# A change to a kernel

A Trainium2 kernel in raw Bass. Each change is traced through the code before it is run; then its result is given, and at the end why.

## The inputs

From the reference program:

~~~python
kernel_name = 'mk_xattn_ffn_d4_seqx_r8_f45ad8'
~~~

The reference program's inputs, by name, type and shape:

~~~text
x: float32 [4, 256, 128]
ctx_1024: float32 [4, 256, 128]
_lenS2: int32 [4]
mask_BxS2_bf1: bool [4, 256]
mask_1x1xSxS2_if1: int32 [1, 1, 256, 256]
L0_xattn_W_q: float32 [128, 128]
L0_xattn_W_k: float32 [128, 128]
L0_xattn_W_v: float32 [128, 128]
L0_xattn_W_o: float32 [128, 128]
L0_ffn_shared_w1: float32 [512, 128]
L0_ffn_shared_b1: float32 [512]
L0_ffn_shared_w2: float32 [128, 512]
L0_ffn_shared_b2: float32 [128]
L0_ffn_router_w: float32 [8, 128]
L0_ffn_router_b: float32 [8]
L0_ffn_spec_w1: float32 [8, 512, 128]
L0_ffn_spec_b1: float32 [8, 512]
L0_ffn_spec_w2: float32 [8, 128, 512]
L0_ffn_spec_b2: float32 [8, 128]
L1_xattn_wq: float32 [128, 128, 8]
L1_xattn_wk: float32 [128, 128, 8]
L1_xattn_wv: float32 [128, 128, 8]
L1_xattn_bu: float32 [128, 8]
L1_xattn_bv: float32 [128, 8]
L1_xattn_wo: float32 [128, 8, 128]
L1_xattn_pos_w: float32 [128, 128]
L1_ffn_g1: float32 [128]
L1_ffn_be1: float32 [128]
L1_ffn_mix_w: float32 [128, 128]
L1_ffn_mix_b: float32 [128]
L1_ffn_g2: float32 [128]
L1_ffn_be2: float32 [128]
L1_ffn_router_w: float32 [128, 8]
L1_ffn_w1: float32 [8, 128, 512]
L1_ffn_b1: float32 [8, 512]
L1_ffn_w2: float32 [8, 512, 128]
L1_ffn_b2: float32 [8, 128]
L2_xattn_w_q: float32 [128, 128]
L2_xattn_w_k: float32 [128, 128]
L2_xattn_w_v: float32 [128, 128]
L2_xattn_w_o: float32 [128, 128]
L2_ffn_Wr: float32 [128, 8]
L2_ffn_W1: float32 [8, 128, 512]
L2_ffn_W2: float32 [8, 512, 128]
L3_xattn_Wq: float32 [128, 128]
L3_xattn_bq: float32 [128]
L3_xattn_Wk: float32 [128, 128]
L3_xattn_bk: float32 [128]
L3_xattn_Wv: float32 [128, 128]
L3_xattn_bv: float32 [128]
L3_xattn_Wo: float32 [128, 128]
L3_xattn_bo: float32 [128]
L3_ffn_wr: float32 [128, 8]
L3_ffn_br: float32 [8]
L3_ffn_w1: float32 [8, 128, 512]
L3_ffn_b1: float32 [8, 512]
L3_ffn_w2: float32 [8, 512, 128]
L3_ffn_b2: float32 [8, 128]
~~~

## The kernel

This version passes the check below. Parts that the changes do not touch are left out, as marked.

~~~python
import concourse.bass as bass
from concourse import mybir
from contextlib import ExitStack
B, S, D = 4, 256, 128
TOK = B * S
NT = TOK // 128
F, E = 512, 8
FC = F // 128
H1 = 8
BH1 = B * H1
POS = 128
PAIR = H1 // 2
# ... lines 13 to 21 left out
LAYER_OF = {"a0": 0, "a2": 1, "a3": 2}
PAIRS = ((0, 0), (0, 1), (0, 2), (1, 0), (1, 1), (2, 0))
STACK_ROWS = {"a0": ((0, 0, 6),), "a2": ((0, 0, 4), (64, 4, 6)), "a3": ((0, 0, 4), (64, 4, 6))}
# ... lines 25 to 31 stand in the diff
SHARED = {"f0": 4, "f1": 0, "f2": 0, "f3": 0}
CAP = TOK // 2
MORE = {"f0": 7, "f1": 7, "f2": 7, "f3": 3}
# ... lines 35 to 39 left out
def build(nc, A, out):
# ... lines 41 to 44 left out
    with ctx:
        def sb(name, shape, dt=fp32):
            return ctx.enter_context(nc.sbuf_tensor(name, shape, dt))
        made = {}
        def sem(name):
            if name not in made:
                made[name] = ctx.enter_context(nc.semaphore(name.replace(".", "_")))
# ... lines 52 to 58 stand in the diff
            **dict.fromkeys(("attT", "ate", "out"), lambda k: B)}.items()}
        sorted_blocks = {k: E + MORE[k] for k in MIXTURES}
# ... lines 61 to 87 left out
        def quads_at(key, s):
            starts = [(hf, q, max(hf * all_blocks[key] + SHARED[key] + 4 * q - 1, 0)) for hf in range(2) for q in range(quads[key])]
            starts = [(hf, q, all_blocks[key] + 1 if (key, hf, q) == ("f1", 1, 0) else at_step) for hf, q, at_step in starts]
# ... lines 91 to 101 stand in the diff
        AHEAD = [("AT", 0), ("AT", 1), ("bst", 0), ("AR", 0), ("AR", 1), ("bv", 0), ("bv", 1), ("gT", 0), ("gT", 1),
                 ("CVO", 0), ("CVO", 1)]
# ... lines 104 to 109 left out
        def at(key, name, v):
            base = 0
            for k, total in COUNTS[name]:
                if k == key:
                    assert 0 < v <= total, (key, name, v)
                    return sem(name), base + v
                base += total
            raise KeyError(key)
# ... lines 118 to 123 left out
        def place(name, at_byte, shape, dt=fp32):
            return nc.alloc_sbuf_tensor_at(name, shape, dt, offset=arena + at_byte)
        x = sb("x_res", [128, NT, D])
        xn = place("xn", 0, [128, NT, D])
        xm = sb("xm", [128, NT, D])
        nT = [place("nT0", 4096, [128, TOK]), sb("nT1", [128, TOK])]
# ... lines 130 to 132 left out
        big = sb("big", [128, 18440])
        late = sb("late", [128, 8192])
# ... lines 135 to 138 left out
        half = sb("half", [128, NT])
        stats = sb("stats", [128, NT, 6])
        mv = sb("mv", [128, NT, 2])
        rstd = sb("rstd", [128, NT])
# ... lines 143 to 146 left out
        QKT = sb("QKT", [128, 2 * TOK])
        QT, KT = QKT[:, 0:TOK], QKT[:, TOK:2 * TOK]
        spare = sb("spare", [128, 1536])
# ... lines 150 to 159 left out
        rows = sb("rows", [128, 7, D])
# ... lines 161 to 198 left out
        Va = late[:, 0:4096].rearrange("p (t h w) -> p t h w", t=NT, w=32)
# ... lines 200 to 203 left out
        zrow = sb("zrow", [128, 2 * D])
# ... lines 205 to 209 left out
        before, every = (tables[:, 64 * i:64 * (i + 1)].bitcast(bf16) for i in range(2))
# ... lines 211 to 224 left out
        temps = [Temps(hf) for hf in range(2)]
        def got(key, hf):
# ... lines 227 to 250 stand in the diff
            w = {("f0", 0): KT, ("f0", 1): spare, ("f1", 0): late[:, 6144:7168], ("f2", 0): late[:, 4096:5120],
                 ("f3", 0): late[:, 4096:5120], ("f3", 1): late[:, 5120:6144]}.get((key, hf), xmw)
            return w[:, 0:4 * TOPK[key] * D].rearrange("p (t k d) -> p t k d", t=4, k=TOPK[key])
# ... lines 254 to 257 left out
        scratch = nc.dram_tensor("parts_scratch", [2, len(PAIRS), 128, TOK], bf16, kind="Internal").ap()
        bank = [ctx.enter_context(nc.psum_tensor(f"bank{i}", [128, 512], fp32)) for i in range(8)]
# ... lines 260 to 266 stand in the diff
        NEXT = {"f1": "a2", "f2": "a3"}
        KEYS_STEP = {"f1": 11, "f2": 11}
        AFTER = dict(zip(ORDER, ORDER[1:]))
        BEFORE = dict(zip(ORDER[1:], ORDER))
        def x_ready(eng, key, hf=1):
            n = len(ORDER) if key == "out" else ORDER.index(key)
            if n == 0:
                eng.wait_ge(sem(f"ld.x{hf}"), 16)
            elif ORDER[n - 1] in MIXTURES:
                eng.wait_ge(*at(ORDER[n - 1], "acc", hf + 1))
            elif ORDER[n - 1] == "a1":
                eng.wait_ge(*at("a1", "x", 4 * (hf + 1)))
            else:
                eng.wait_ge(*at(ORDER[n - 1], "x", 2 * (hf + 1)))
        @block.sync
        def _(sp):
# ... lines 283 to 289 left out
            sp.dma_start(leni[:, :], bass.AP(A["lens"].tensor, 0, [[0, 128], [1, B]])).then_inc(sem("ld.lens"), 16)
# ... lines 291 to 294 left out
                     (rows[:, :, :], bass.AP(A["rows"].tensor, 0, [[0, 128], [D, 7], [1, D]])),
# ... lines 296 to 302 left out
            def stack_out(key, side, half=None):
# ... lines 304 to 332 stand in the diff
            def own_in():
                sp.wait_ge(sem("st.own"), 16 * 8)
                sp.wait_ge(sem("c.zero"), 16)
                for j in range(4):
                    sp.dma_start(Ks[MAX_ROW:MAX_ROW + 12, j:16:4, :], own_dram[:, j:j + 1, :].broadcast_to([12, 4, TOK])).then_inc(sem("ld.own"), 16)
            def no_maxima():
                sp.wait_ge(*at("a2", "ST", narrow["a2"]))
                sp.dma_start(big[MAX_ROW:MAX_ROW + 12, 0:8192].rearrange("p (k c) -> p k c", c=2 * D),
                             zrow[MAX_ROW:MAX_ROW + 12, 0:2 * D].unsqueeze(1).broadcast_to([12, 32, 2 * D])).then_inc(sem("ld.nomax"), 16)
            def maxima_to_rows(key, g):
                b, h = divmod(4 * g, NARROW[key][0])
                sp.wait_ge(*at(key, "nte", g + 1))
                sp.dma_start(Qs[MAX_ROW:MAX_ROW + 12, h:h + 4, S * b:S * (b + 1)], nmT[g % 2][0:12, :].unsqueeze(1).broadcast_to([12, 4, S]))\
                  .then_inc(sem(f"nq{g % 2}"), 16)
            stack_out("a0", 1, 0)
# ... lines 348 to 357 stand in the diff
            sp.wait_ge(sem("c.zrow"), 2)
            for hf in range(2):
                sp.dma_start(rows_sorted[hf].rearrange("(p r) c -> p r c", p=128),
                             zrow[:, 0:D].unsqueeze(1).broadcast_to([128, SORTED_ROWS // 128, D])).then_inc(sem(f"cleared{hf}"), 16)
# ... lines 362 to 390 left out
            def rows_in(key, hf):
                if (key, hf) == ("f0", 0):
                    sp.wait_ge(*at("a0", "ST", narrow["a0"]))
                sp.wait_ge(sem(f"sent{hf}"), sent_total(key))
                for q in range(quads[key]):
                    n = quad_blocks(key, q)
                    sp.dma_start(got(key, hf)[:, 512 * q:512 * q + 128 * n].rearrange("p (e c) -> p e c", c=D),
                                 rows_sorted[hf][512 * q:512 * q + 128 * n, :].rearrange("(e r) c -> r e c", r=128))\
                      .then_inc(received(key, hf, q)[0], 16)
# ... lines 400 to 407 left out
            for i in range(8):
                sp.dma_start(own_dram[:, :, 128 * i:128 * (i + 1)], own[0:12, :, :]).then_inc(sem("st.own"), 16)
# ... lines 410 to 423 left out
            sp.wait_ge(*at("f0", "bd", 2 * all_blocks["f0"]))
# ... lines 425 to 428 left out
                    expert("f1", e)
# ... lines 430 to 455 stand in the diff
            rows_in("f2", 0)
# ... lines 457 to 459 left out
            rows_in("f2", 1)
# ... lines 461 to 467 stand in the diff
            rows_in("f3", 0)
# ... lines 469 to 480 left out
        def _(pool):
# ... lines 482 to 509 left out
            def layer_norm_rstd(name):
                ts = slice(tiles_of(name)[0], tiles_of(name)[-1] + 1)
                pool.wait_ge(*at(name, "mv", 1))
                link(pool.tensor_scalar(rstd[:, ts], mv[:, ts, 1], LN_EPS, None, ALU.add))
                pool.tensor_tensor(rstd[:, ts], rstd[:, ts], half[:, ts], ALU.pow).then_inc(sem("rstd"), 1)
                pool.wait_ge(*at(name, "rstd", 1))
            def dispatch_tables():
                pool.wait_ge(*at("a0", "va", 2))
                pool.wait_ge(*at("a0", "qt", 2))
# ... lines 519 to 536 left out
            def fetch_results(key, hf, tiles=range(4)):
                if 0 in tiles:
                    for q in range(quads[key]):
                        pool.wait_ge(*stored(key, hf, q))
                for t in tiles:
                    for k in range(TOPK[key]):
                        pool.indirect_dma_start(gathered(key, hf)[:, t, k, :], None, rows_sorted[hf],
                                                bass.IndirectOffsetOnAxis(idx[:, k, 4 * hf + t:4 * hf + t + 1], 0)).then_inc(sem(f"fetched{4 * hf + t}"), 16)
# ... lines 545 to 553 left out
            def maxima_parts(key, groups):
                for g in groups:
                    pool.wait_ge(*at(key, "nm", 4 * g + 4))
                    if g >= 2:
                        pool.wait_ge(*at(key, "nt", g - 1))
                    f = negmax[:, g % 2]
                    p = nmp[:, g % 2].rearrange("p t (c h) -> p t c h", c=3)
                    link(pool.tensor_copy(p[:, :, 0, :], f))
                    link(pool.tensor_tensor(f, f, p[:, :, 0, :], ALU.subtract))
                    link(pool.tensor_copy(p[:, :, 1, :], f))
                    pool.tensor_tensor(p[:, :, 2, :], f, p[:, :, 1, :], ALU.subtract).then_inc(sem("nmp"), 1)
# ... lines 565 to 570 left out
            for name in norms:
                layer_norm_rstd(name)
                if name == "a0.1":
                    own_rows(own[:, :, :])
# ... lines 575 to 588 stand in the diff
                key = {"f1c": "f1", "f1": ""}.get(key, key)
# ... lines 590 to 609 left out
        def _(dve):
# ... lines 611 to 616 left out
            def norm_stats(key, hf, src):
                n = norms.index(f"{key}.{hf}")
                if n:
                    dve.wait_ge(*at(norms[n - 1], "xn", len(tiles_of(norms[n - 1]))))
                for t in tiles_of(norms[n]):
                    ins = v.bn_stats(stats[:, t, :], src[:, t, :])
                link(ins)
                for t in tiles_of(norms[n]):
                    ins = v.bn_aggr(mv[:, t, :], stats[:, t, :])
                ins.then_inc(sem("mv"), 1)
            def norm_apply(key, hf, src, dst):
                dve.wait_ge(*at(f"{key}.{hf}", "rstd", 1))
                for t in tiles_of(f"{key}.{hf}"):
# ... lines 630 to 640 stand in the diff
            def mask_row():
                dve.wait_ge(sem("ld.lens"), 16)
                dve.wait_ge(sem("c.const"), 2)
                dve.wait_ge(sem("c.rows"), 2)
# ... lines 645 to 657 left out
            v.memset(zrow[:, :], 0.0).then_inc(sem("c.zrow"), 1)
            v.memset(spare[96:128, 0:256].bitcast(bf16), 1.0).then_inc(sem("c.zrow"), 1)
            def split_step(src, cols, i, done, into=parts):
# ... lines 661 to 667 left out
                else:
                    v.tensor_tensor(p2, f, p1, ALU.subtract).then_inc(sem(done), 1)
            def split(src, cols, done, into=parts):
                for i in range(4):
                    split_step(src, cols, i, done, into)
            def keys_parts(key, steps=range(4)):
                n = LAYER_OF[key]
# ... lines 675 to 682 stand in the diff
                if key == "a0":
                    dve.wait_ge(sem("c.Va"), 1)
                Vk = Va[:, :, 0:H, :]
                v.memset(Vk[:, :, :, d:d + 1], 1.0)
                for c in range(2):
# ... lines 688 to 695 left out
                    ins.then_inc(sem("va"), 1)
            def attention(key):
# ... lines 698 to 700 left out
                if key == "a0":
# ... lines 702 to 704 left out
                    dve.wait_ge(*at(key, "kt", 1))
                    split(KT, slice(0, 512), "kp")
                    query_parts(key, 0)
                    dve.wait_ge(*at(key, "kt", 2))
# ... lines 709 to 713 left out
                    values(key)
# ... lines 715 to 721 stand in the diff
                    dve.wait_ge(*at(key, "ot", g + 1))
# ... lines 723 to 742 left out
                for i in range(n + L + 15):
# ... lines 744 to 761 left out
                    b, j = divmod(i - L - 10, H)
# ... lines 763 to 779 stand in the diff
                    if i == 2 * H + L + 12:
                        norm_apply(ffn_key, 0, x, xn)
# ... lines 782 to 789 left out
            def choose(key, hf):
# ... lines 791 to 794 left out
                if key in ("f0", "f3"):
                    r = int(key == "f3")
                    v.tensor_tensor(lgh, src, rb[:, r:r + 1, :].broadcast_to([128, 4, E]), ALU.add).then_inc(sem("lgc"), 1)
# ... lines 798 to 843 left out
            def weights(key, hf):
                ts = slice(4 * hf, 4 * hf + 4)
                dve.wait_ge(*at(key, "ex", hf + 1))
                second = lg[:, ts, :]
                link(v.scalar_tensor_tensor(second, sel[:, ts, :], 1.0, ex[:, ts, :], ALU.is_equal, ALU.mult))
                link(v.tensor_reduce(wts[:, 1, ts], second, AX.X, ALU.add))
                if key == "f1":
                    link(v.tensor_reduce(tsum[:, ts], ex[:, ts, :], AX.X, ALU.add))
                else:
                    link(v.tensor_scalar(tsum[:, ts], wts[:, 1, ts], 1.0, None, ALU.add))
                link(v.reciprocal(wts[:, 0, ts], tsum[:, ts]))
                link(v.tensor_tensor(wts[:, 1, ts], wts[:, 1, ts], wts[:, 0, ts], ALU.mult))
            def combine(key, hf, tiles=range(4)):
                n = sum(TOPK[k] for k in MIXTURES[:MIXTURES.index(key) + 1])
                y = gathered(key, hf)
                if SHARED[key]:
                    dve.wait_ge(*at(key, "bs", hf + 1))
                for k in range(TOPK[key]):
                    for t in (4 * hf + i for i in tiles):
                        if k == 0:
                            dve.wait_ge(sem(f"fetched{t}"), 16 * n)
                        if TOPK[key] == 1:
                            ins = v.tensor_tensor(x[:, t, :], y[:, t - 4 * hf, 0, :], x[:, t, :], ALU.add)
                        else:
                            ins = v.scalar_tensor_tensor(x[:, t, :], y[:, t - 4 * hf, k, :], wts[:, k, t:t + 1], x[:, t, :], ALU.mult, ALU.add)
                    if k < TOPK[key] - 1:
                        link(ins)
                if 3 in tiles:
                    ins.then_inc(sem("acc"), 1)
                else:
                    link(ins)
# ... lines 875 to 915 left out
            def position_scores(t):
                for c in range(2):
# ... lines 918 to 920 left out
                    if c == 0 and t == 3:
                        for q in range(4):
                            dve.wait_ge(*stored("f0", 1, q))
# ... lines 924 to 928 left out
            def mixture(key):
                nb, N = all_blocks[key], 2 * all_blocks[key]
                nxt = AFTER.get(key)
# ... lines 932 to 943 left out
                def finished(n):
                    hf, kind, j = block_of(key, n)
                    k, c, last = group_of(key, n)
# ... lines 947 to 949 left out
                    if kind == "shared":
                        xs = x[:, 4 * hf:4 * hf + 4, :]
                        v.tensor_tensor(xs, xs, bank[k][:, :].rearrange("p (t d) -> p t d", d=D), ALU.add).then_inc(sem("bs"), 1)
# ... lines 953 to 964 left out
                def shared_bias(hf):
                    dve.wait_ge(sem("w.slot8"), 16)
                    dve.wait_ge(*at(f"{key}.{hf}", "xn", 4))
# ... lines 968 to 971 left out
                for s in range(N + 2):
# ... lines 973 to 1007 left out
                    if key in NEXT:
# ... lines 1009 to 1011 left out
                        if s == nb + 8:
                            norm_apply(nxt, 0, x, xn)
# ... lines 1014 to 1025 stand in the diff
                            x_ready(dve, nxt, 0)
                            norm_stats(nxt, 0, x)
# ... lines 1028 to 1092 left out
            def inner_layer(hf, stage):
# ... lines 1094 to 1097 left out
                elif stage == 1:
                    norm_apply("f1", hf, x, xn)
                    dve.wait_ge(*at(f"f1.{hf}", "xn", 4))
                    norm_stats("f1b", hf, xn)
                elif stage == 2:
                    norm_apply("f1b", hf, xn, xm)
                    dve.wait_ge(*at(f"f1b.{hf}", "xn", 4))
# ... lines 1105 to 1116 left out
                elif stage == 4:
                    norm_apply("f1c", hf, xm, xn)
                    dve.wait_ge(*at(f"f1c.{hf}", "xn", 4))
                    link(v.tensor_tensor(xn[:, ts, :], xn[:, ts, :], row(3, 4), ALU.mult))
                    v.tensor_tensor(xn[:, ts, :], xn[:, ts, :], row(4, 4), ALU.add).then_inc(sem("f1.n2"), 1)
# ... lines 1122 to 1129 left out
        def _(act):
# ... lines 1131 to 1135 left out
            def copy_T(key, hf, dst):
                act.wait_ge(*at(f"{key}.{hf}", "tr", 1))
                cols = piece(key, hf)
# ... lines 1139 to 1147 stand in the diff
                    ins = a.activation(qt, src, ACT.Copy, scale=scale)
                ins.then_inc(sem("qt"), 1)
            def exponentials(key, hf):
# ... lines 1151 to 1164 stand in the diff
                        ins = a.activation(kt, bank[M[c]][:, :], ACT.Identity, bias=qkb[:, 1:2])
                    else:
                        ins = a.activation(kt, bank[M[c]][:, :], ACT.Copy)
                    ins.then_inc(sem("kt"), 1)
            def attention(key):
# ... lines 1170 to 1180 stand in the diff
                load_table(key, ACT.Exp)
                late_half = key != "a0"
                if late_half:
                    exponentials(BEFORE[key], 1)
                L = LAG[key]
                def maxima_turned(g):
# ... lines 1187 to 1189 left out
                    a.activation(nmT[g % 2][0:12, :], bank[7][0:12, 0:256], ACT.Copy).then_inc(sem("nte"), 1)
                if late_half:
                    for q in range(quads[BEFORE[key]]):
                        act.wait_ge(*stored(BEFORE[key], 1, q))
                for i in range(n + L + 15):
# ... lines 1195 to 1202 left out
                            .then_inc(sem("e"), 1)
                    g, j = divmod(i - L - 6, 4)
# ... lines 1205 to 1211 stand in the diff
                    b, j = divmod(i - L - 8, H)
                    if j == 0 and 1 <= b <= B:
                        act.wait_ge(*at(key, "attT", b))
# ... lines 1215 to 1223 stand in the diff
                    if i == 2 * H + L + (14 if key == "a0" else 15):
                        copy_T(ffn_key, 0, nT[1])
                    if i == 2 * H + L + 25 and TOPK[ffn_key] == 2:
                        exponentials(ffn_key, 0)
            def clear(dst):
                a.activation(dst, zrow[:, :].unsqueeze(1).broadcast_to(list(dst.shape)), ACT.Copy).then_inc(sem("c.zero"), 1)
            def evacuate_ahead(i):
# ... lines 1231 to 1246 left out
                elif name[0] == "CVO":
                    act.wait_ge(*at("f0", "plan", 2))
# ... lines 1249 to 1251 left out
                else:
                    for q in range(4):
                        act.wait_ge(*stored("f0", 0, q))
                    ins = a.activation(Vp[:, name[1], part], src, ACT.Copy)
                ins.then_inc(sem("a1.wa"), 1)
            def mixture(key):
                nb, N = all_blocks[key], 2 * all_blocks[key]
                func = {"f0": ACT.Gelu_apprx_tanh, "f1": ACT.Silu, "f2": ACT.Relu, "f3": ACT.Gelu}[key]
                nxt = AFTER.get(key)
                load_table(key, func)
                def turned(hf, q):
                    act.wait_ge(*at(key, "bT", hf * quads[key] + q + 1))
                    n = 128 * quad_blocks(key, q)
                    a.activation(got(key, hf)[:, 512 * q:512 * q + n], bank[(hf * quads[key] + q) % 2][:, 0:n], ACT.Copy).then_inc(sem("bx"), 1)
# ... lines 1266 to 1278 left out
                for s in range(N + 2):
# ... lines 1280 to 1296 left out
                    if key == "f0":
# ... lines 1298 to 1300 left out
                        if s == 30:
                            copy_T("a1", 0, nT[0])
# ... lines 1303 to 1311 stand in the diff
                def probabilities(i):
# ... lines 1313 to 1321 left out
                def turned(i):
# ... lines 1323 to 1325 left out
                    a.activation(PTw[i % 2], bank[2 + i % 2][:, :], ACT.Copy).then_inc(sem("a1.pt"), 1)
                def values(i):
                    t, c = divmod(i, 2)
                    act.wait_ge(sem("a1.V"), i + 1)
                    a.activation(Vp[:, TILES_AHEAD + t, 512 * c:512 * (c + 1)], bank[M[c]][:, :], ACT.Copy).then_inc(sem("a1.v"), 1)
# ... lines 1331 to 1358 left out
        def _(pe):
            mm, tr = nc.tensor.matmul, nc.tensor.transpose
            reader = {}
            def take(k):
                if k in reader:
                    pe.wait_ge(*reader.pop(k))
                return bank[k]
            def turn(key, hf, src, ready):
# ... lines 1367 to 1372 left out
                reader[k] = at(f"{key}.{hf}", "nT", 1)
            def turn_norm(key, hf):
# ... lines 1375 to 1384 stand in the diff
                pe.wait_ge(*at(f"{'f1n' if key == 'f1' else key}.{hf}", "nT", 1))
# ... lines 1386 to 1390 left out
                ins.then_inc(sem("lg"), 1)
# ... lines 1392 to 1400 stand in the diff
                    mm(dst[:, :], aw[:, w + 1, :], cT[:, 512 * c:512 * (c + 1)], start=True, stop=True).then_inc(sem("k"), 1)
                    reader[M[c]] = at(key, "kt", c + 1)
# ... lines 1403 to 1413 left out
            def attention(key):
                H, d, _ = NARROW[key]
                G = H // 4
                n = B * H
# ... lines 1418 to 1434 stand in the diff
                    pe.wait_ge(sem("ld.mask"), 16)
                    pe.wait_ge(sem("ld.aw2"), 16)
                else:
# ... lines 1438 to 1440 left out
                    if key == "a3":
# ... lines 1442 to 1453 stand in the diff
                        o = dst[:, 256 * t:256 * (t + 1)]
# ... lines 1455 to 1458 left out
                    ins.then_inc(sem("S"), 1)
# ... lines 1460 to 1467 left out
                def turn_mask():
# ... lines 1469 to 1475 left out
                    reader[7] = (sem("c.maddT"), 1)
# ... lines 1477 to 1493 left out
                def probs_v(g):
                    b, h = divmod(4 * g, H)
                    pe.wait_ge(*at(key, "e", 4 * g + 4))
                    if g == 0:
                        pe.wait_ge(*at(key, "va", 2))
# ... lines 1499 to 1525 left out
                for i in range(n + L + 15):
# ... lines 1527 to 1541 left out
                    if j == 0 and 1 <= b <= B:
                        out_transpose(b - 1)
# ... lines 1544 to 1552 stand in the diff
                        turn_norm(ffn_key, 0)
                    if key != "a0" and i == 2 * H + L + 17:
# ... lines 1555 to 1602 left out
            def position_scores(t):
# ... lines 1604 to 1606 left out
                if t in (0, 4):
                    pe.wait_ge(*at(f"a1.{t // 4}", "nT", 1))
                for c in range(2):
# ... lines 1610 to 1612 left out
                    reader[M[c]] = (sem("a1.r"), 2 * t + c + 1)
            def mixture(key):
                nb, N = all_blocks[key], 2 * all_blocks[key]
                nxt = AFTER.get(key)
# ... lines 1617 to 1627 left out
                def up_block(n):
                    hf, kind, j = block_of(key, n)
                    if kind == "shared":
                        pe.wait_ge(*at(f"{key}.{hf}", "nT", 1))
# ... lines 1632 to 1652 left out
                def down_block(n):
# ... lines 1654 to 1658 left out
                    k, place_, last = group_of(key, n)
# ... lines 1660 to 1669 left out
                for s in range(N + 2):
# ... lines 1671 to 1702 left out
                    if s == ks:
                        keys(nxt)
# ... lines 1705 to 1713 stand in the diff
                elif stage == 1:
                    pe.wait_ge(*at(f"f1.{hf}", "nT", 1))
# ... lines 1716 to 1721 left out
                    reader[k] = (sem("f1.m"), hf + 1)
                else:
                    turn("f1n", hf, xn, lambda t: (sem("f1.n2"), hf + 1))
            def wide_attention():
                def scores(i):
# ... lines 1727 to 1740 left out
                    reader[i % 2] = (sem("a1.nm"), 2 * (i + 1))
                def turned(i):
# ... lines 1743 to 1748 left out
                    reader[2 + i % 2] = (sem("a1.pt"), i + 1)
                def heads_out(i):
# ... lines 1751 to 1766 left out
                    reader[4 + i % 2] = (sem("a1.acc"), i + 1)
                def values(i):
# ... lines 1769 to 1771 left out
                    reader[M[c]] = (sem("a1.v"), i + 1)
# ... lines 1773 to 1798 left out
def kernel(**inputs):
# ... lines 1800 to 1803 left out
    T = lambda a, *p: np.ascontiguousarray(np.transpose(a, p or None))
    cols = lambda a: np.ascontiguousarray(a.reshape(-1, 128).T)
# ... lines 1806 to 1845 left out
~~~

## The check

Each version is built for the chip and then run in the instruction-level simulator with its race detector on. The run must end, and the outputs must be finite and agree with the reference within bounds. A version can fail by a data race, a semaphore race, a deadlock, NaN or inf, wrong values, a read of memory that it has not written, or a refusal by the build. The simulator fills memory that was never written with NaN and refuses most reads of bytes that still belong to an earlier tile.

## Change 1, to the kernel above

~~~diff
--- before.py
+++ after.py
@@ -25,7 +25,7 @@
 RUNS = (((0, 3, 0), (3, 2, 1), (5, 1, 2)), ((0, 3, None), (3, 2, None), (5, 1, 0)))
 MASK_ROW = 96
 MAX_ROW = 80
-SECOND_HALF = {"a2": 15, "a3": 15}
+LATER = {2: 14, 3: 21}
 LAG = {"a0": 8, "a2": 11, "a3": 11}
 MIXTURES = ("f0", "f1", "f2", "f3")
 TOPK = {"f0": 2, "f1": 2, "f2": 2, "f3": 1}
@@ -52,7 +52,7 @@
             return made[name]
         narrow = {k: B * h for k, (h, _, _) in NARROW.items()}
         COUNTS = {n: [("a0", c("a0")), ("a2", c("a2")), ("a3", c("a3"))] for n, c in {
-            **dict.fromkeys(("k", "kt", "v", "va"), lambda k: 2), **dict.fromkeys(("q", "qt", "qp"), lambda k: 2 if k == "a0" else 3), "kp": lambda k: 2 if k == "a0" else 1,
+            **dict.fromkeys(("k", "kt", "v", "va"), lambda k: 2), **dict.fromkeys(("q", "qt", "qp"), lambda k: 2 if k == "a0" else B), "kp": lambda k: 2 if k == "a0" else 1,
             **dict.fromkeys(("S", "nm", "e", "ST", "pv"), lambda k: narrow[k]),
             **dict.fromkeys(("nmp", "nt", "nte", "oe", "ot", "att"), lambda k: narrow[k] // 4),
             **dict.fromkeys(("nq0", "nq1"), lambda k: 2 * narrow[k] if k != "a0" else 0),
@@ -91,11 +91,16 @@
             return [(hf, q) for hf, q, at_step in starts if at_step == s]
         def sent_total(key):
             return 16 * 4 * sum(TOPK[k] for k in MIXTURES[:MIXTURES.index(key) + 1])
+        def tiles_of(name):
+            key, hf = name.split(".")
+            if key in ("a2", "a3"):
+                return range(2 * int(hf), 2 * int(hf) + 2)
+            return range(4 * int(hf), 4 * int(hf) + 4)
         halves = lambda keys: [f"{k}.{hf}" for k in keys for hf in range(2)]
         inner = lambda keys: [f"{k}.{hf}" for hf in range(2) for k in keys]
-        pieces = lambda key: [f"{key}.0", f"{key}.h", f"{key}.1"]
+        pieces = lambda key: [f"{key}.{i}" for i in range(B)]
         norms = halves(("a0", "f0", "a1")) + inner(("f1", "f1b", "f1c")) + pieces("a2") + halves(("f2",)) + pieces("a3") + halves(("f3",))
-        COUNTS |= {"mv": [(k, 1) for k in norms], "rstd": [(k, 1) for k in norms], "xn": [(k, 2 if k[:3] in ("a2.", "a3.") and k[3] != "1" else 4) for k in norms]}
+        COUNTS |= {"mv": [(k, 1) for k in norms], "rstd": [(k, 1) for k in norms], "xn": [(k, len(tiles_of(k))) for k in norms]}
         turns = halves(("a0", "f0", "a1")) + inner(("f1", "f1n")) + pieces("a2") + halves(("f2",)) + pieces("a3") + halves(("f3",))
         COUNTS |= {n: [(k, 1) for k in turns] for n in ("tr", "nT")}
         COUNTS["x"] = [("a0", B), ("a1", NT), ("a2", B), ("a3", B)]
@@ -227,24 +232,19 @@
             if hf:
                 return stage
             return {"f0": big[:, 8192:10240], "f1": late[:, 4096:6144]}.get(key, QKT)
-        def tiles_of(name):
-            key, hf = name.split(".")
-            if key in ("a2", "a3"):
-                return {"0": range(0, 2), "h": range(2, 4), "1": range(4, 8)}[hf]
-            return range(4 * int(hf), 4 * int(hf) + 4)
         def piece(key, hf):
             if hf is None:
                 return slice(0, TOK)
             ts = tiles_of(f"{key}.{hf}")
             return slice(128 * ts[0], 128 * (ts[-1] + 1))
-        def place_of(key, hf):
-            return [f"{key}.0", f"{key}.h", f"{key}.1"].index(f"{key}.{hf}") + 1 if key != "a0" else hf + 1
-        def written(side, half):
-            return sem(("st.wk" if side else "st.wq") + ("all" if half is None else str(half))), 16
-        def writes(key, side, half):
+        def written(key, side, hf):
+            n = LAYER_OF[key]
             if side:
-                return max(LAYER_OF[key], 1)
-            return LAYER_OF[key] + int(half != "h")
+                return sem("st.wk"), 48 * (hf + 1 if n == 0 else n + 2)
+            return sem("st.wq"), 48 * (hf + 1 if n == 0 else 4 * n + hf - 1)
+        def landed(key, hf):
+            n = LAYER_OF[key]
+            return sem(f"st.q{hf % 2}"), 16 if n == 0 else 64 * n - 16 + 32 * (hf // 2)
         def keys_of(key):
             return late[:, 6144:7168] if key == "a3" else KT
         def gathered(key, hf):
@@ -260,7 +260,7 @@
         M = [6, 7]
         PVB = [4, 5]
         def bank_of(name, usual):
-            return 7 if name in ("f1.0", "f1n.0") else M[usual]
+            return {"f1.0": 7, "f1n.0": 7, "a0.0": PVB[1]}.get(name, M[usual])
         block = ctx.enter_context(nc.Block())
         SMALL = 16 * 8
         ORDER = ["a0", "f0", "a1", "f1", "a2", "f2", "a3", "f3"]
@@ -304,29 +304,31 @@
                 cols = piece(key, half)
                 src_parts = parts if side or key != "a0" else parts0
                 if side:
-                    sp.wait_ge(*at(key, "kp", 1 + (half or 0)))
+                    sp.wait_ge(*at(key, "kp", 1 + (half if key == "a0" else 0)))
                     if key == "a3":
                         sp.wait_ge(*at("a2", "ST", narrow["a2"]))
                     elif key == "a2":
                         sp.wait_ge(sem("a1.pv"), UNITS)
                 else:
-                    sp.wait_ge(*at(key, "qp", place_of(key, half)))
+                    sp.wait_ge(*at(key, "qp", half + 1))
                 for first, n, part in RUNS[side]:
                     src = src_parts[:, 0:n, cols] if part is None else \
                         src_parts[:, part:part + 1, cols].broadcast_to([128, n, cols.stop - cols.start])
                     sp.dma_start(scratch[side, first:first + n, :, cols].rearrange("r p t -> p r t"), src)\
-                      .then_inc(*written(side, half))
+                      .then_inc(written(key, side, half)[0], 16)
             def stack_in(key, side, half=None):
                 H, d, _ = NARROW[key]
                 cols = piece(key, half)
+                if side:
+                    cols = slice(512 * half, 512 * (half + 1))
                 dst = (Qs, Ks)[side]
                 if key == "a2":
                     sp.wait_ge(sem("c.zero"), 16)
-                sp.wait_ge(written(side, half)[0], 48 * writes(key, side, half))
+                sp.wait_ge(*written(key, side, half))
                 src = scratch[side].rearrange("r (i h) t -> (r i) h t", h=H)
                 for row, r0, r1 in STACK_ROWS[key]:
                     sp.dma_start(dst[row:row + (r1 - r0) * d, 0:H, cols], src[r0 * d:r1 * d, :, cols])\
-                      .then_inc(sem(("st.kall" if half is None else f"st.k{half}") if side else f"st.q{half}"), 16)
+                      .then_inc(sem(f"st.k{half}") if side else landed(key, half)[0], 16)
             def stack(key, side, half=None):
                 stack_out(key, side, half)
                 stack_in(key, side, half)
@@ -348,10 +350,11 @@
             stack_out("a0", 0, 0)
             stack_in("a0", 1, 0)
             stack_in("a0", 0, 0)
-            stack_out("a0", 1, 1)
             sp.wait_ge(sem("c.maskrow"), 1)
             sp.dma_start(Ks[MASK_ROW:MASK_ROW + 1, 1:8, :], Ks[MASK_ROW:MASK_ROW + 1, 0:1, :].broadcast_to([1, 7, TOK]))\
               .then_inc(sem("ld.mask"), 16)
+            sp.wait_ge(*landed("a0", 0))
+            stack_out("a0", 1, 1)
             stack_out("a0", 0, 1)
             stack_in("a0", 1, 1)
             stack_in("a0", 0, 1)
@@ -430,26 +433,27 @@
             rows_in("f1", 0)
             for q in range(3):
                 y_out("f1", 0, q)
+            rows_in("f1", 1)
             y_out("f1", 0, 3)
-            rows_in("f1", 1)
             stack_out("a2", 1)
             own_in()
-            stack_in("a2", 1)
+            stack_in("a2", 1, 0)
             y_out("f1", 1, 0)
             y_out("f1", 1, 1)
             def attention_transfers(key, before, nxt):
                 stack(key, 0, 0)
                 y_out(before, 1, 2)
-                stack_out(key, 0, "h")
+                stack_out(key, 0, 1)
                 y_out(before, 1, 3)
-                stack_in(key, 0, "h")
+                stack_in(key, 0, 1)
+                stack_in(key, 1, 1)
                 sp.wait_ge(*at(before, "bd", 2 * all_blocks[before]))
                 for g in range(16):
-                    if g == 4:
-                        stack_out(key, 0, 1)
+                    if g in (4, 6):
+                        stack_out(key, 0, g // 2)
                     maxima_to_rows(key, g)
-                    if g == 4:
-                        stack_in(key, 0, 1)
+                    if g in (4, 6):
+                        stack_in(key, 0, g // 2)
                     if 7 <= g < 15:
                         expert(nxt, g - 7)
             attention_transfers("a2", "f1", "f2")
@@ -461,7 +465,7 @@
             y_out("f2", 0, 2)
             stack_out("a3", 1)
             y_out("f2", 0, 3)
-            stack_in("a3", 1)
+            stack_in("a3", 1, 0)
             y_out("f2", 1, 0)
             y_out("f2", 1, 1)
             attention_transfers("a3", "f2", "f3")
@@ -575,14 +579,21 @@
                     maxima_parts("a0", range(4))
                     dispatch_tables()
                     maxima_parts("a0", range(4, 8))
+                if name == "f0.0":
                     wide_tables()
-                if name in ("a2.h", "a3.h"):
-                    for t in range(4):
-                        fetch_results(BEFORE[name[:2]], 1, [t])
-                        if t < 3:
-                            maxima_parts(name[:2], [t])
                 if name in ("a2.1", "a3.1"):
-                    maxima_parts(name[:2], range(3, 13))
+                    maxima_parts(name[:2], [0])
+                    fetch_results(BEFORE[name[:2]], 1, [0])
+                    maxima_parts(name[:2], [1])
+                    fetch_results(BEFORE[name[:2]], 1, [1])
+                    maxima_parts(name[:2], [2])
+                if name in ("a2.2", "a3.2"):
+                    fetch_results(BEFORE[name[:2]], 1, [2])
+                    maxima_parts(name[:2], [3])
+                    fetch_results(BEFORE[name[:2]], 1, [3])
+                    maxima_parts(name[:2], [4])
+                if name in ("a2.3", "a3.3"):
+                    maxima_parts(name[:2], range(5, 13))
                 if name in ("f2.0", "f3.0"):
                     maxima_parts(BEFORE[name[:2]], range(13, 16))
                 key, hf = name.split(".")
@@ -630,11 +641,11 @@
                     v.tensor_scalar(dst[:, t, :], src[:, t, :], mv[:, t, 0:1], rstd[:, t:t + 1],
                                     ALU.subtract, ALU.mult).then_inc(sem("xn"), 1)
             def query_parts(key, hf):
-                dve.wait_ge(*at(key, "qt", place_of(key, hf)))
+                dve.wait_ge(*at(key, "qt", hf + 1))
                 if key == "a0":
                     split(QT, slice(512 * hf, 512 * (hf + 1)), "qp", parts0)
                     return
-                dve.wait_ge(written(1, None)[0], 48 * writes(key, 1, None))
+                dve.wait_ge(*written(key, 1, 1))
                 split(QT, piece(key, hf), "qp")
             def row(i, n=NT):
                 return rows[:, i:i + 1, :].broadcast_to([128, n, D])
@@ -675,8 +686,8 @@
                 for i in steps:
                     if i == 0:
                         dve.wait_ge(*at(key, "kt", 2))
-                        for hf in (0, 1, "h")[:1 + n]:
-                            dve.wait_ge(written(0, hf)[0], 48 * (n if hf != "h" else n - 1))
+                        last = {"a2": ("a0", 1), "a3": ("a2", B - 1)}[key]
+                        dve.wait_ge(*written(last[0], 0, last[1]))
                     split_step(keys_of(key), slice(0, TOK), i, "kp")
             def values(key):
                 H, d, _ = NARROW[key]
@@ -715,7 +726,7 @@
                     query_parts(key, 1)
                     masks()
                 ffn_key = AFTER[key]
-                L, start = LAG[key], SECOND_HALF.get(key)
+                L = LAG[key]
                 def normalise(g):
                     b, j = g // G, g % G
                     src = bank[PVB[g % 2]][:, 256:512].rearrange("p (t h w) -> p t h w", t=2, w=32)
@@ -763,17 +774,16 @@
                     if j == 0 and 1 <= b <= B:
                         residual(b - 1)
                     late_half = key != "a0"
-                    if late_half and i == start - 4:
-                        weights(BEFORE[key], 1)
-                    if late_half and i == start:
-                        combine(BEFORE[key], 1)
-                    if late_half and i == start:
-                        x_ready(dve, key, 1)
-                        norm_stats(key, 1, x)
-                    if late_half and i == start + 1:
-                        norm_apply(key, 1, x, xn)
-                    if late_half and i == start + 5:
-                        query_parts(key, 1)
+                    for hf, start in LATER.items() if late_half else ():
+                        if i == start - 4 and hf == 2:
+                            weights(BEFORE[key], 1)
+                        if i == start:
+                            combine(BEFORE[key], 1, (2 * hf - 4, 2 * hf - 3))
+                            norm_stats(key, hf, x)
+                        if i == start + 1:
+                            norm_apply(key, hf, x, xn)
+                        if i == start + 5:
+                            query_parts(key, hf)
                     if i == 2 * H + L + 11:
                         x_ready(dve, ffn_key, 0)
                         norm_stats(ffn_key, 0, x)
@@ -1014,12 +1024,12 @@
                         if s == nb + 10:
                             combine(key, 0, (2, 3))
                             x_ready(dve, nxt, 0)
-                            norm_stats(nxt, "h", x)
+                            norm_stats(nxt, 1, x)
                         if s == nb + 11:
                             query_parts(nxt, 0)
-                            norm_apply(nxt, "h", x, xn)
+                            norm_apply(nxt, 1, x, xn)
                         if s == nb + 14:
-                            query_parts(nxt, "h")
+                            query_parts(nxt, 1)
                     elif s == nb + 8:
                         combine(key, 0)
                         if nxt:
@@ -1139,9 +1149,9 @@
                 a.activation(dst[:, cols], bank[bank_of(f"{key}.{hf}", 0)][:, 0:cols.stop - cols.start], ACT.Copy).then_inc(sem("nT"), 1)
             def queries(key, hf):
                 scale = NARROW[key][2]
-                act.wait_ge(*at(key, "q", place_of(key, hf)))
+                act.wait_ge(*at(key, "q", hf + 1))
                 cols = piece(key, hf)
-                qt, src = QT[:, cols], bank[M[int(hf != 1)]][:, 0:cols.stop - cols.start]
+                qt, src = QT[:, cols], bank[M[int(key != "a0" and hf < 2 or hf == 0)]][:, 0:cols.stop - cols.start]
                 if key == "a3":
                     ins = a.activation(qt, src, ACT.Identity, bias=qkb[:, 0:1])
                 else:
@@ -1151,14 +1161,13 @@
                 act.wait_ge(*at(key, "d", hf + 1))
                 exh = ex[:, 4 * hf:4 * hf + 4, :]
                 a.activation(exh, exh, ACT.Exp).then_inc(sem("ex"), 1)
-            ones = spare[96:128, 0:256]
+            def fill(dst, src, done):
+                a.activation(dst.rearrange("p (k c) -> p k c", c=2 * D), src.unsqueeze(1).broadcast_to([dst.shape[0], 16, 2 * D]), ACT.Copy)\
+                 .then_inc(sem(done), 1)
             act.wait_ge(sem("c.zrow"), 2)
-            a.activation(big[96:128, 0:4096].rearrange("p (k c) -> p k c", c=2 * D),
-                         ones.unsqueeze(1).broadcast_to([32, 16, 2 * D]), ACT.Copy).then_inc(sem("c.rows"), 1)
-            a.activation(big[96:128, 8192:12288].rearrange("p (k c) -> p k c", c=2 * D),
-                         zrow[96:128, :].unsqueeze(1).broadcast_to([32, 16, 2 * D]), ACT.Copy).then_inc(sem("c.rows"), 1)
-            def project(key):
-                for c in range(2):
+            fill(big[96:128, 0:4096], spare[96:128, 0:256], "c.rows")
+            def project(key, halves_=(0, 1)):
+                for c in halves_:
                     act.wait_ge(*at(key, "k", c + 1))
                     kt = keys_of(key)[:, 512 * c:512 * (c + 1)]
                     if key == "a3":
@@ -1170,11 +1179,12 @@
                 H, d, scale = NARROW[key]
                 n = B * H
                 if key == "a0":
-                    project(key)
+                    project(key, (0,))
                     copy_T(key, 0, nT[0])
                     queries(key, 0)
-                    a.activation(Va[:, :, :, :].rearrange("p t h w -> p (t h w)").rearrange("p (k c) -> p k c", c=2 * D),
-                                 zrow[:, :].unsqueeze(1).broadcast_to([128, 16, 2 * D]), ACT.Copy).then_inc(sem("c.Va"), 1)
+                    project(key, (1,))
+                    fill(big[96:128, 8192:12288], zrow[96:128, :], "c.rows")
+                    fill(late[:, 0:4096], zrow[:, :], "c.Va")
                     copy_T(key, 1, nT[0])
                     queries(key, 1)
                 ffn_key = AFTER[key]
@@ -1205,7 +1215,7 @@
                     if j == 0 and 0 <= g < n // 4:
                         act.wait_ge(*at(key, "pv", 4 * g + 4))
                         if key == "a0" and g == 0:
-                            act.wait_ge(written(0, 1)[0], 48)
+                            act.wait_ge(*written("a0", 0, 1))
                         if g >= 2:
                             act.wait_ge(*at(key, "ot", g - 1))
                         a.activation(Os[g % 2][:, :], bank[PVB[g % 2]][:, 0:256], ACT.Copy).then_inc(sem("oe"), 1)
@@ -1215,9 +1225,10 @@
                         if b >= 3:
                             act.wait_ge(*at(key, "out", b - 2))
                         a.activation(attT[(b - 1) % 2][:, :], bank[6][:, 0:256], ACT.Copy).then_inc(sem("ate"), 1)
-                    if late_half and i == SECOND_HALF[key] + 3:
-                        copy_T(key, 1, nT[0])
-                        queries(key, 1)
+                    for hf, start in LATER.items() if late_half else ():
+                        if i == start + 3:
+                            copy_T(key, hf, nT[0])
+                            queries(key, hf)
                     if key == "a2" and i == 2:
                         act.wait_ge(sem("c.masksT"), 1)
                         a.activation(maddT[:, :, :], bank[7][:, :].rearrange("p (c q) -> p c q", c=2), ACT.Copy).then_inc(sem("c.maddT"), 1)
@@ -1303,9 +1314,9 @@
                     if s == KEYS_STEP.get(key, 99):
                         project(nxt)
                     if key in NEXT and s in (nb + 9, nb + 12):
-                        copy_T(nxt, 0 if s == nb + 9 else "h", nT[0])
+                        copy_T(nxt, int(s != nb + 9), nT[0])
                     if key in NEXT and s in (nb + 10, nb + 13):
-                        queries(nxt, 0 if s == nb + 10 else "h")
+                        queries(nxt, int(s != nb + 10))
             def wide_attention():
                 load_table("a1", ACT.Exp)
                 exponentials("f0", 1)
@@ -1375,10 +1386,10 @@
                 turn(key, hf, xn, lambda t: at(f"{key}.{hf}", "xn", t - tiles_of(f"{key}.{hf}")[0] + 1))
             def queries(key, hf):
                 pe.wait_ge(*at(f"{key}.{hf}", "nT", 1))
-                k, cols = M[int(hf != 1)], piece(key, hf)
+                k, cols = M[int(key != "a0" and hf < 2 or hf == 0)], piece(key, hf)
                 dst = take(k)
                 mm(dst[:, 0:cols.stop - cols.start], aw[:, 4 * LAYER_OF[key], :], nT[0][:, cols], start=True, stop=True).then_inc(sem("q"), 1)
-                reader[k] = at(key, "qt", place_of(key, hf))
+                reader[k] = at(key, "qt", hf + 1)
             def logits(key, hf):
                 nTk = nT[1]
                 pe.wait_ge(sem("ld.small"), SMALL)
@@ -1392,9 +1403,9 @@
                 reader[k] = at(key, "lgc", hf + 1)
             pe.wait_ge(sem("c.const"), 1)
             pe.wait_ge(sem("ld.qk"), 16)
-            def keys(key):
+            def keys(key, halves_=(0, 1)):
                 w = 4 * LAYER_OF[key]
-                for c in range(2):
+                for c in halves_:
                     if key == "a0":
                         pe.wait_ge(sem(f"ld.ctx{c}"), 16)
                     dst = take(M[c])
@@ -1418,17 +1429,15 @@
                 w = 4 * LAYER_OF[key]
                 L = LAG[key]
                 if key == "a0":
-                    keys(key)
+                    keys(key, (0,))
                     turn_norm(key, 0)
                     queries(key, 0)
+                    keys(key, (1,))
                     values(key)
                     turn_norm(key, 1)
                     queries(key, 1)
                 ffn_key = AFTER[key]
-                if key == "a0":
-                    pe.wait_ge(sem("st.k0"), 16)
-                else:
-                    pe.wait_ge(sem("st.kall"), 32 * LAYER_OF[key])
+                pe.wait_ge(sem("st.k0"), 16 + 32 * LAYER_OF[key])
                 if key == "a0":
                     pe.wait_ge(sem("c.rows"), 2)
                     pe.wait_ge(sem("c.own"), 1)
@@ -1442,12 +1451,10 @@
                         pe.wait_ge(sem("ld.nomax"), 16)
                 def scores(i):
                     b, h = divmod(i, H)
-                    if h == 0 and b % 2 == 0:
-                        pe.wait_ge(sem(f"st.q{b // 2}"), 16 + 32 * LAYER_OF[key])
-                    if h == 0 and b == 1 and key != "a0":
-                        pe.wait_ge(sem("st.qh"), 32 * LAYER_OF[key])
-                    if h == 0 and b == 2 and key == "a0":
-                        pe.wait_ge(sem("st.k1"), 16)
+                    if h == 0 and (b % 2 == 0 or key != "a0"):
+                        pe.wait_ge(*landed(key, b // 2 if key == "a0" else b))
+                    if h == 0 and b == 2:
+                        pe.wait_ge(sem("st.k1"), 16 + 32 * LAYER_OF[key])
                     mask = key == "a2" and not mask_on_vector(key, i)
                     dst = take(i % 2)
                     for t in range(2):
@@ -1544,9 +1551,10 @@
                     b, j = divmod(i - L - 9, H)
                     if j == 0 and 1 <= b <= B:
                         out_project(b - 1)
-                    if key != "a0" and i == SECOND_HALF[key] + 3:
-                        turn_norm(key, 1)
-                        queries(key, 1)
+                    for hf, start in LATER.items() if key != "a0" else ():
+                        if i == start + 3:
+                            turn_norm(key, hf)
+                            queries(key, hf)
                     if key == "a2" and i == 2:
                         turn_mask()
                     if i == 2 * H + L + 14:
@@ -1705,9 +1713,9 @@
                     if s == ks + 2:
                         values(nxt)
                     if key in NEXT and s in (nb + 9, nb + 12):
-                        turn_norm(nxt, 0 if s == nb + 9 else "h")
+                        turn_norm(nxt, int(s != nb + 9))
                     if key in NEXT and s in (nb + 10, nb + 13):
-                        queries(nxt, 0 if s == nb + 10 else "h")
+                        queries(nxt, int(s != nb + 10))
             def inner_layer(hf, stage):
                 if stage == 0:
                     turn("f1", hf, xm, lambda t: (sem("f1.n"), hf + 1))
~~~

### Trace

**Step 1. The diff by hunk.**
- Constants: `SECOND_HALF` becomes `LATER = {2: 14, 3: 21}`.
- `COUNTS`: q/qt/qp become B=4 for a2 and a3.
- `tiles_of` moves up, four pieces of two tiles each; `xn` counts follow.
- `written` and `landed` replace per-half semaphores: st.wk, st.wq, st.q0, st.q1.
- `bank_of`: "a0.0" goes to bank 5.
- `stack_out`/`stack_in`: key columns split in halves, st.k0/st.k1.
- SP: a0 order, f1 order, `attention_transfers` with g in (4, 6).
- Pool: `wide_tables`, `fetch_results` and `maxima_parts` are reordered.
- DVE: `query_parts`, `keys_parts` waits; the late half becomes two pieces, and its `x_ready` goes.
- ACT: `fill`, `project(key, halves_)`, c.rows and c.Va order, late copies.
- PE: `keys(key, halves_)`, waits, late turns.

**Step 2. Do the totals of st.wk and st.wq match?**
Each `stack_out` has three DMAs, so 48. Side 1: a0 gives 48 and 96, a2 48*3=144, a3 48*4=192. Four outs make 192. Side 0: a0 48, 96; a2 48*(3+hf)=144..288; a3 48*(7+hf)=336..480. Ten outs make 480. Could a wait be met by later increments? SP issues out 1 of a2 only after `stack(key, 0, 0)` waited for 144, and outs 2 and 3 each follow the preceding in. For a0, both `stack_in` waits for half 0 stand before the half-1 outs. These totals are unambiguous.

**Step 3. `landed`.**
a0 adds 16 to each of st.q0 and st.q1. a2 adds 32 per piece: pieces 0/1 reach 48, pieces 2/3 reach 80. a3: 112 and 144. Can piece 2's increments meet PE's wait for piece 0? SP reaches g=4 after `maxima_to_rows(key, 3)`, which waits for nte 4, hence scores 0..15, hence PE has passed `landed(key, 0)`. Piece 3 is issued after nte 7 (g=6), so heads up to 27 are scored and PE has passed b=1 at i=16. st.k0: 16, 48, 80, matching `16 + 32 * LAYER_OF[key]`; st.k1 likewise, since `stack_in(key, 1, 1)` now exists. Both hold.

**Step 4. a0 start-up: deadlock?**
PE: keys 0 on bank 6, turn a0.0 on bank 5, queries 0 on bank 7 (`hf == 0`), keys 1 on bank 7 after qt 1. ACT: kt 1, copy, qt 1, kt 2, then c.rows 2 and c.Va. The orders agree, and ACT's queries select the same bank. `mask_row` on DVE waits for c.rows 2, now later than before; its call is in left-out lines, so its place relative to the a0.0 norm is undecided. `fill` covers 16*256=4096 columns for each of its three destinations, and every source row range equals the destination's partitions. The moved `wide_tables` depends on left-out waits.

**Step 5. Late pieces against SP and Pool, H=16, L=11.**
Step i=10 computes the weights. i=14: combine tiles 4,5; stats of tiles 4,5; i=15 apply; i=17 PE turn, ACT copy; i=19 `query_parts(2)` gives qp 3. Piece 3: 21, 22, 24, 26 (qp 4). SP at g=4 waits for qp 3, at g=6 for qp 4; scores b=2 begin at i=32, b=3 at i=48. Pool gives fetched4 and fetched5 after parts 0 and 1, needing nm 8; fetched7 follows parts 3, needing nm 16, and DVE waits at i=21. The exact lag of nm is left out, but no printed wait closes a cycle.

**Step 6. Banks of late pieces.**
For hf 2 and 3 both turn and query use bank 6: `take(k)` waits for nT and then leaves qt as the reader. The attention output uses bank 6 from about i=35, past i=24. Columns are 256 wide, within one bank. The `parts` columns of the pieces are disjoint (512:768, 768:1024), and the key split was waited for by `written(key, 1, 1)`. `keys_parts` for a3 waits for 288, the last a2 query out. No overlap.

**Step 7. The removed `x_ready`: what orders stats after combine?**
Removed: `x_ready(dve, key, 1)`, which resolved to `dve.wait_ge(*at(ORDER[n - 1], "acc", 2))`. Now:
`combine(BEFORE[key], 1, (2 * hf - 4, 2 * hf - 3))` followed directly by `norm_stats(key, hf, x)`.
Piece 2, i=14: tiles (0, 1), so t=4,5. 3 is not in tiles, so the end is `link(ins)`, the kernel's completion wait between dependent DVE instructions by its use everywhere (its body is left out). Stats of tiles 4,5 are guarded.
Piece 3, i=21: tiles (2, 3), so t=6,7. For k=0, `link(ins)` closes the pair. For k=1 (TOPK of f1 and f2 is 2) the writes to x[:, 6, :] and x[:, 7, :] end in `ins.then_inc(sem("acc"), 1)`, with no link.
Does `norm_stats` wait? It waits for `at(norms[n - 1], "xn", 2)`, the two applies of a2.2 issued at i=15, before these writes. So that wait does not cover them. Then `v.bn_stats(stats[:, t, :], src[:, t, :])` reads x tile 6 and tile 7. No line stands between the two calls.

**Step 8. Is queue order enough?**
The Trainium skill's page "VectorE: DVE Perf Modes" says the pipeline drain does not make a same-engine read-after-write safe, and measures stale reads with no semaphore between consecutive ops. Tile 7's write and its read are separated only by the tile-6 bn_stats; tile 6's by the tile-7 write. An intervening op may hide it on silicon, but the race detector needs an order, and neither access pair has one. The mixture path keeps `x_ready(dve, nxt, 0)` after `combine(key, 0, (2, 3))`, the same shape, and so is ordered. The later i=22 apply waits for rstd, too late for the i=21 read.

**Step 9. Forecast.**
The semaphore totals, bank choices and transfer order hold in the printed lines. The position of `mask_row` is the one unresolved deadlock risk. The certain fault is in a2 at i=21: bn_stats on x tiles 6 and 7 reads what the last combine writes, with acc incremented but never waited for in between. It recurs in a3. It should be reported as a data race in SBUF.

Verdict before the run: it fails with a data race (chance of passing: 5 in 100).

### Result

The version failed with a data race.

~~~text
RaceCondition: Single-core race (core 0)
READ(x_res) without proper synchronization with prior op WRITE(x_res) which is DVE instruction #867, but this READ is only synchronized with DVE instructions through #866.
Prior Instruction I-3506 : DVE TensorScalarPtr wait:S[dve_chain]>=238 out=[dt.float32@x_res_set+768:[[1024, 128], [1, 128]]] in=[dt.float32@xm_set+640:[[1024, 128], [1, 128]], dt.float32@wts_set+14:[[16, 128], [1, 1]], dt.float32@x_res_set+768:[[1024, 128], [1, 128]]] op0=AluOpType.mult reverse0=False op1=AluOpType.add reverse1=False apply_transpose=False is_tensor_scalar_addr=False is_scalar_tensor_tensor=True is_tensor_tensor_scan=False negate_second_output=False 
Current Instruction I-3509 : DVE BNStats wait:S[xn]>=54 out=[dt.float32@stats_set+36:[[48, 128], [1, 6]]] in=[dt.float32@x_res_set+768:[[1024, 128], [1, 128]]] 
~~~

## Trying a fix

Step 7 found this: `x_res_set+768` is tile 6, `wts_set+14` is k=1, t=6, and the `BNStats` wait `S[xn]>=54` covers only the a2.2 applies. The repair waits for acc 2, for piece 3 only; piece 2 is linked and would deadlock.

~~~diff
--- before.py
+++ after.py
@@ -780,4 +780,6 @@
                         if i == start:
                             combine(BEFORE[key], 1, (2 * hf - 4, 2 * hf - 3))
+                            if hf == 3:
+                                x_ready(dve, key, 1)
                             norm_stats(key, hf, x)
                         if i == start + 1:
~~~

For a2 and a3, `x_ready` resolves to acc 2 of the mixture before, which the last DVE write to tile 7 raises just ahead of the wait; in-order completion covers tile 6. No count changes and no cycle can form, since the increment is already issued. The remaining risk is a fault that the first one hid, in the late pieces, the Pool order or the transfers of a2 and a3. The printed waits there look sound. Chance of passing: 80 in 100.

The patched version passed the check.

The run confirms that the added wait removes the reported race and that nothing else fails the check; the patched version was not run on a chip. It cures the fault: acc 2 is raised by the last combine write, and the next statistics read waits for it. The two-piece split stays whole. One word of the cause is false: "covers only the a2.2 applies"; 54 counts every apply up to a2.2.

## Why change 1 failed

The deciding rule comes from the message: a DVE read needs a wait or an explicit drain that covers the earlier DVE write. Before the change, `x_ready(dve, key, 1)` stood between the whole combine and `norm_stats`.

The VectorE page's measurements had one intervening DVE op remove the staleness, and each tile here has one op between write and read. Harm on a chip is therefore unclear and not run.

The trace in hindsight. Step 7 decided it, and it holds: it found the `acc` increment without a wait. Step 8 rightly kept queue order and the intervening op apart. The meaning of `link(ins)` rested on left-out lines; the message's `dve_chain` wait makes a completion chain likely. Step 4's doubt about where `mask_row` stands and step 5's doubt about the nm lag are settled for the simulator, since the patched version passed. Step 9 was wrong to call the position of `mask_row` the one unresolved deadlock risk: step 4 had also left the waits of `wide_tables` open, and step 5 the nm lag. The recurrence in a3 follows from the same calls, since the last write of `combine` ends in the bare `acc` increment whatever `TOPK` is, but it was not reported; the patched version's wait covers it too.

To carry over. When a combine-then-statistics sequence is split into pieces and a wait is dropped, follow each piece to its last write: one branch may end in a completion link, another in a bare increment that the next DVE read never waits for.
